# A change to a kernel

A Trainium2 kernel in raw Bass. Each change is traced through the code before it is run; then its result is given, and at the end why.

## The inputs

From the reference program:

~~~python
kernel_name = 'mk_hybrid_d1_jaxref_r8_64bb93'
~~~

The reference program's inputs, by name, type and shape:

~~~text
L0_attn_a_x: float32 [8, 512, 128]
L0_attn_a_Wq: float32 [128, 128]
L0_attn_a_Wk: float32 [128, 128]
L0_attn_a_Wv: float32 [128, 128]
L0_attn_a_Wb: float32 [16, 128]
L0_attn_a_Wo: float32 [128, 128]
L0_attn_a_conv_q: float32 [128, 4]
L0_attn_a_conv_k: float32 [128, 4]
L0_attn_a_conv_v: float32 [128, 4]
L0_attn_a_o_norm_w: float32 [8]
L0_attn_b_Wq: float32 [128, 128]
L0_attn_b_Wk: float32 [128, 128]
L0_attn_b_Wv: float32 [128, 128]
L0_attn_b_Wo: float32 [128, 128]
L0_attn_b_bo: float32 [128]
L0_ffn_Wg: float32 [128, 8]
L0_ffn_W1: float32 [8, 128, 256]
L0_ffn_W2: float32 [8, 256, 128]
~~~

## The kernel

This version passes the check below. Parts that the changes do not touch are left out, as marked.

~~~python
from contextlib import ExitStack
import concourse.bass as bass
from concourse import mybir
F32 = mybir.dt.float32
F32R = mybir.dt.float32r
ALU = mybir.AluOpType
ACT = mybir.ActivationFunctionType
AX_X = mybir.AxisListType.X
B, L, D = 8, 512, 128
H, HD = 16, 8
KC = 4
E, FF = 8, 256
EV = E // 2
CH = 64
NCH = L // CH
NT = B * CH
J = NT // 128
BS = 4
NB = CH // BS
O_GROUPS = ((0, 6), (6, 12), (12, NB))
PAIRS = BS * (BS - 1) // 2
FC = FF // 128
HV = HD + 1
# ... lines 24 to 26 left out
def due(count):
    return not isinstance(count, int) or count > 0
def held(eng, count):
    return count if isinstance(count, int) else eng.snap(eng.to_reg(count))
def bc(ap, axis, n):
    ap = ap.unsqueeze(axis)
    shape = list(ap.shape)
    shape[axis] = n
    return ap.to_broadcast(shape)
def build(nc, d, out):
    with ExitStack() as ctx:
        def sb(name, shape, dtype=F32):
            return ctx.enter_context(nc.sbuf_tensor(name, shape, dtype))
        def sem(name):
            return ctx.enter_context(nc.semaphore(name))
# ... lines 42 to 48 stand in the diff
        wtap_h = sb("wtap_h", [128, 3 * KC + 1, D], F32R)
        wtap_l = sb("wtap_l", [128, 3 * KC + 1, D], F32R)
# ... lines 51 to 60 left out
        w2 = sb("w2", [128, E, FC, D])
# ... lines 62 to 83 left out
        pin = sb("pin", [128, 2, HD, CH])
# ... lines 85 to 87 left out
        wv = sb("wv", [128, 2 * HD, CH])
# ... lines 89 to 92 left out
        prod = prod_mem[:].rearrange("p (n m e j) -> p n m e j", n=NB, m=HD, e=HV)
# ... lines 94 to 96 left out
        hist = hist_mem[:].rearrange("p (n m d s) -> p n m d s", n=NB + 1, m=HD, d=HD)
# ... lines 98 to 113 left out
        xf = sb("xf", [128, J, D])
        xfT = sb("xfT", [128, NT])
# ... lines 116 to 123 stand in the diff
        pick = sb("pick", [128, J, E])
        psum = sb("psum", [128, J])
        rsum = sb("rsum", [128, J])
        gate = sb("gate", [128, J, E])
        gate_now = sb("gate_now", [128, J, E])
# ... lines 129 to 150 left out
        lin_at = [slice(oq_size + NT * k, oq_size + NT * (k + 1)) for k in range(3)]
        lin = oq_mem[:, lin_at[0]].rearrange("p (j d) -> p j d", j=J)
        linT = oq_mem[:, lin_at[1]]
# ... lines 154 to 161 stand in the diff
        s_beta = nc.dram_tensor("s_beta", [NCH, B, H, CH], F32, kind="Internal").ap()
        s_o = nc.dram_tensor("s_o", [B, H, HD, CH], F32, kind="Internal").ap()
# ... lines 164 to 175 left out
        beta_ready, silu_ready = sem("beta_ready"), sem("silu_ready")
        squared, norms, norm_max = sem("squared"), sem("norms"), sem("norm_max")
# ... lines 178 to 184 stand in the diff
        o_squared, o_norms, o_log = sem("o_squared"), sem("o_norms"), sem("o_log")
        o_rnorm, on_ready, o_projected = sem("o_rnorm"), sem("on_ready"), sem("o_projected")
# ... lines 187 to 190 left out
        routed, route, lsub_ready = sem("routed"), sem("route"), sem("lsub_ready")
        pexp_ready, gate_ready, gate_taken = sem("pexp_ready"), sem("gate_ready"), sem("gate_taken")
        z_ready, hid_ready, y_part = sem("z_ready"), sem("hid_ready"), sem("y_part")
        even_scaled, odd_scaled = sem("even_scaled"), sem("odd_scaled")
        added, odd_added = sem("added"), sem("odd_added")
# ... lines 196 to 204 left out
        x3_ready = sem("x3_ready")
        psum_inv = sem("psum_inv")
# ... lines 207 to 223 stand in the diff
        @block.sync
        def _(sp):
            def load_x(c):
                taken = held(sp, J * c)
                sp.wait_ge(go, 1)
                if due(taken):
                    sp.wait_ge(xn_ready, taken)
                sp.dma_start(x_in[:].rearrange("p j d -> p (j d)"), d["x"][c]).then_inc(x_loaded, 16)
            def pairs_out(c):
# ... lines 233 to 238 left out
                    sp.dma_start(s_qkv[c, z].rearrange("b p t -> p b t"),
                                 qkv[:, z, :].rearrange("p (b t) -> p b t", b=B)).then_inc(qkv_stored, 16)
# ... lines 241 to 251 stand in the diff
                                 s_qkv[c, z + 1].rearrange("b (h d) t -> (b h) (d t)", h=H)).then_inc(kv_loaded, 16)
                sp.dma_start(beta_p[:], s_beta[c].rearrange("b h t -> (b h) t")).then_inc(kv_loaded, 16)
            def q_in(c):
                last, matched, stored = held(sp, c), held(sp, 3 * c), held(sp, 16 * 4 * (c + 1))
                sp.wait_ge(go, 1)
                sp.wait_ge(qkv_stored, stored)
                if due(last):
                    sp.wait_ge(q_turned, last)
                    sp.wait_ge(qk_products, matched)
                sp.dma_start(q_p[:].rearrange("p d t -> p (d t)"),
                             s_qkv[c, 0].rearrange("b (h d) t -> (b h) (d t)", h=H)).then_inc(q_loaded, 16)
            def heads_out(c):
                last, this, stored = held(sp, c), held(sp, NG * (c + 1)), held(sp, 16 * (c + 1))
# ... lines 265 to 270 left out
                sp.wait_ge(o_stored, stored)
# ... lines 272 to 284 left out
            def load_mid(c):
                last, stored = held(sp, c), held(sp, 16 * (c + 1))
# ... lines 287 to 349 left out
        def _(pool):
# ... lines 351 to 362 left out
            tt = nc.gpsimd.tensor_tensor
            keys, values = wv[:, 0:HD], wv[:, HD:2 * HD]
            by_step = wv[:].rearrange("p f (n j) -> p f j n", j=BS)
            k_step = pin[:, 0].rearrange("p d (n j) -> p d j n", j=BS)
            q_step = q_p[:].rearrange("p d (n j) -> p d j n", j=BS)
            turned = q_t[:].rearrange("p (n j) d -> p n j d", j=BS)
            def delta_keys(c):
# ... lines 370 to 376 stand in the diff
                    last = tt(kk[:, :, FIRST[i]:FIRST[i + 1]], by_step[:, 0:HD, i + 1:], bc(k_step[:, :, i], 2, BS - 1 - i),
                              ALU.mult)
                    last.then_inc(pre, 1)
                tt(values, pin[:, 1], bc(beta_p[:], 1, HD), ALU.mult).then_inc(pre, 1)
            def delta_solve(c):
                base = PRE_OPS * c + 2 + BS - 1
                pool.wait_ge(kdot_ready, c + 1)
                for i in range(BS - 1):
                    part = wv_part[:, :, 0:BS - 1 - i]
                    pool.wait_ge(pre, base + 2 * i)
                    tt(part, bc(by_step[:, :, i], 2, BS - 1 - i), bc(kdot[:, FIRST[i]:FIRST[i + 1]], 1, 2 * HD), ALU.mult
                       ).then_inc(pre, 1)
                    pool.wait_ge(pre, base + 2 * i + 1)
                    tt(by_step[:, :, i + 1:], by_step[:, :, i + 1:], part, ALU.subtract).then_inc(pre, 1)
            def delta_queries(c):
# ... lines 392 to 395 left out
                tt(qk[:, :, 0], q_step[:, :, 0], k_step[:, :, 0], ALU.mult).then_inc(qk_products, 1)
                tt(qk[:, :, 1:3], bc(q_step[:, :, 1], 2, 2), k_step[:, :, 2:4], ALU.mult).then_inc(qk_products, 1)
                tt(qk[:, :, 3], q_step[:, :, 2], k_step[:, :, 3], ALU.mult).then_inc(qk_products, 1)
            def delta_outputs(c, g):
                first, end = O_GROUPS[g]
                n, at = slice(first, end), GROUP_OPS * (NG * c + g)
# ... lines 402 to 432 left out
            def step1(i, ahead=True, moe=True):
                if ahead:
                    delta_keys(i + 1)
                if not moe:
                    delta_outputs(i, 0)
                if ahead:
                    delta_solve(i + 1)
                if moe:
                    delta_outputs(i, 0)
                    moe_add(i - 2, 3)
                if ahead:
                    delta_queries(i + 1)
                delta_outputs(i, 1)
                if moe:
                    moe_add(i - 2, 5)
                    moe_finish(i - 2)
                delta_outputs(i, 2)
# ... lines 450 to 466 left out
        def _(act):
            def norm_rows(src, dst, neg_mean, square_sum, rstd, c, mean_ready, centred, squared, log, ready, done):
# ... lines 469 to 479 left out
                nc.scalar.activation(rstd[:], square_sum[:], ACT.Ln, bias=eps_ln[:], scale=1.0 / D).then_inc(log, 1)
                act.wait_ge(log, c + 1)
                nc.scalar.activation(rstd[:], rstd[:], ACT.Exp, scale=-0.5).then_inc(ready, 1)
                act.wait_ge(ready, c + 1)
                for j in range(J):
                    nc.scalar.activation(dst[:, j], dst[:, j], ACT.Copy, scale=rstd[:, j:j + 1]).then_inc(done, 1)
# ... lines 486 to 493 left out
            def lin_rstd(c):
# ... lines 495 to 497 left out
                nc.scalar.activation(rstd[:], rstd[:], ACT.Exp, scale=-0.5).then_inc(rstd_ready, 1)
            def delta_turn(c):
                act.wait_ge(q_loaded, 16 * (c + 1))
# ... lines 501 to 506 stand in the diff
                    act.wait_ge(projected, 4 * c)
                if not first:
                    for x in (xnT_h, xnT_l):
                        nc.scalar.copy(x[:, :, 0:KC - 1], x[:, :, CH:CH + KC - 1]).then_inc(halo_kept, 1)
                    act.wait_ge(halo_kept, 2 * c)
                nc.scalar.copy(xnT_h[:, :, KC - 1:], bank[:, tb, :].rearrange("p (b t) -> p b t", b=B)
                               ).then_inc(xnT_ready, 1)
            def prep_sigmoid(c, z):
                src = bank[:, (QB, KB, QB)[z], :]
                act.wait_ge(projected, 4 * c + z + 1)
                nc.scalar.activation(sig[:, z], src, ACT.Exp, scale=-1.0).then_inc(sig_exp, 1)
                act.wait_ge(sig_exp, 3 * c + z + 1)
                nc.scalar.activation(sig[:, z], sig[:, z], ACT.Ln, bias=one_col[:]).then_inc(sig_log, 1)
                act.wait_ge(sig_log, 3 * c + z + 1)
                nc.scalar.activation(sig[:, z], sig[:, z], ACT.Exp, scale=-1.0).then_inc(sig_ready, 1)
            def prep_beta(c):
# ... lines 523 to 525 left out
                nc.scalar.activation(beta_T[:], bank[0:H, KB, :], ACT.Exp, scale=-1.0).then_inc(beta_exp, 1)
# ... lines 527 to 529 left out
                nc.scalar.activation(beta_T[:], beta_T[:], ACT.Exp, scale=-1.0).then_inc(beta_ready, 1)
# ... lines 531 to 558 left out
            def moe_exp(n):
                act.wait_ge(lsub_ready, n + 1)
                nc.scalar.activation(pexp[:].rearrange("p j e -> p (j e)"), lsub[:].rearrange("p j e -> p (j e)"),
                                     ACT.Exp).then_inc(pexp_ready, 1)
            def moe_split(n):
                act.wait_ge(xfT_ready, n + 1)
                if due(FC * E * n):
                    act.wait_ge(z_ready, FC * E * n)
                nc.scalar.copy(xT_h[:], xfT[:]).then_inc(xT_ready, 1)
            def moe_expert(n, e):
                if due(E * n + e - 1):
                    act.wait_ge(y_part, E * n + e - 1)
                for f in range(FC):
                    act.wait_ge(z_ready, FC * (E * n + e) + f + 1)
                    nc.scalar.activation(hid[:, e % 2, f], bank[:, ZB + f, :], ACT.Relu).then_inc(hid_ready, 1)
# ... lines 574 to 579 left out
            def moe_scale(n, e, wide=True):
                act.wait_ge(y_part, E * n + e + 1)
                if e < 2:
                    act.wait_ge(gate_taken, n + 1)
                if e % 2 == 0:
                    if due(EV * n + e // 2):
                        act.wait_ge(added, EV * n + e // 2)
# ... lines 587 to 589 left out
                elif e > 3:
                    act.wait_ge(odd_added, EV * n + e // 2 - 1)
                for j in range(J):
                    last = nc.scalar.activation((x_odd if e == 1 else y_odd if e % 2 else y_even)[:, j],
# ... lines 594 to 615 stand in the diff
                if moe:
                    moe_expert(n, 3)
# ... lines 618 to 644 stand in the diff
                    prep_norm(c)
            def lin_xT(c):
# ... lines 647 to 649 left out
                nc.scalar.copy(linT, bank[:, TB, :]).then_inc(xnT_ready, 1)
# ... lines 651 to 669 left out
            def lin_outT(c):
                act.wait_ge(lin_transposed, c + 1)
                nc.scalar.copy(linT, bank[:, MB, :]).then_inc(linT_ready, 1)
# ... lines 673 to 677 left out
            nc.scalar.copy(wtap_h[:], wtap).then_inc(taps_split, 1)
# ... lines 679 to 685 left out
            prep_xnT(1, tb=TB)
            prep_norm(0)
            for z in range(3):
                prep_sigmoid(1, z)
            prep_beta(1)
            prep_square(1)
# ... lines 692 to 704 stand in the diff
                moe_scale(n - 1, 7)
                if lin:
                    lin_v(i)
                moe_expert(n, 1)
# ... lines 709 to 734 left out
                if pre:
                    lin_exp(i + 1)
                if lin:
                    moe_exp(n + 1)
                else:
                    moe_scale(n, 7)
# ... lines 741 to 747 stand in the diff
            moe_scale(n, 0)
            moe_scale(n, 1)
            moe_expert(n, 3)
            lin_xT(0)
            moe_scale(n, 2)
            moe_expert(n, 4)
# ... lines 754 to 773 left out
        def _(pe):
# ... lines 775 to 789 left out
            def prep_project(c, z):
                if z == 0:
                    pe.wait_ge(xnT_ready, c + 1)
                    pe.wait_ge(xnT_rest, c + 1)
                if z < 2:
                    if due(c):
                        pe.wait_ge(qk_ready, 2 * c)
                else:
                    pe.wait_ge(silu_ready, 3 * c + 1)
                split_matmul(bank[:, (QB, KB, QB)[z], :],
                             [(KC * z + k, slice(k, k + CH)) for k in range(KC)]).then_inc(projected, 1)
            def prep_beta(c):
                pe.wait_ge(silu_ready, 3 * c + 2)
                split_matmul(bank[:, KB, :], [(3 * KC, slice(KC - 1, KC - 1 + CH))]).then_inc(projected, 1)
# ... lines 804 to 810 left out
            def out_norms(c):
                pe.wait_ge(o_squared, c + 1)
                if due(c):
# ... lines 814 to 819 stand in the diff
                for j in range(J):
                    last = nc.tensor.matmul(bank[:, MB, 128 * j:128 * j + 128], on[:, 128 * j:128 * j + 128], wo_n[:],
# ... lines 822 to 834 left out
            def moe_up(n, e):
                if e == 0:
                    pe.wait_ge(xT_ready, n + 1)
                    pe.wait_ge(xT_rest, n + 1)
                for f in range(FC):
                    if due(FC * (E * n + e - 1) + f + 1):
                        pe.wait_ge(hid_ready, FC * (E * n + e - 1) + f + 1)
                    part = slice(128 * f, 128 * f + 128)
                    nc.tensor.matmul(bank[:, ZB + f, :], w1_h[:, e, part], xT_h[:], start=True, stop=False)
                    nc.tensor.matmul(bank[:, ZB + f, :], w1_h[:, e, part], xT_l[:], start=False, stop=False)
                    nc.tensor.matmul(bank[:, ZB + f, :], w1_l[:, e, part], xT_h[:], start=False, stop=True
                                     ).then_inc(z_ready, 1)
            def moe_down(n, e, wide=True, first=False):
                pe.wait_ge(hid_ready, FC * (E * n + e + 1))
                if e % 2 == 0 and wide and not first:
                    pe.wait_ge(even_scaled, scaled_even(n) + e // 2)
                elif e % 2 == 0:
                    if due(EV * n + e // 2):
                        pe.wait_ge(odd_scaled, EV * n + e // 2)
                elif not wide:
                    pe.wait_ge(added, EV * n + e // 2 + 1)
                elif first:
                    pe.wait_ge(step, 4 * NB * NCH)
                elif due(EV * n + e // 2):
                    pe.wait_ge(odd_scaled, EV * n + e // 2)
                for j in range(J):
                    tokens = slice(128 * j, 128 * j + 128)
                    for f in range(FC):
                        last = nc.tensor.matmul(bank[:, y_bank(e, wide), tokens], hid[:, e % 2, f, tokens], w2[:, e, f],
                                                start=(f == 0), stop=(f == FC - 1))
                last.then_inc(y_part, 1)
            def moe_expert(n, e, wide=True, first=False):
                moe_up(n, e)
                if e >= 1:
# ... lines 869 to 896 stand in the diff
                if moe:
# ... lines 898 to 907 stand in the diff
                    moe_down(n, E - 1, wide=False)
# ... lines 909 to 911 left out
            prep_transpose(0, tb=TB)
# ... lines 913 to 931 left out
            def lin_project(c):
# ... lines 933 to 938 left out
                for b in range(B):
                    for par in range(2):
                        last = nc.tensor.matmul(bank[64 * par:64 * par + 64, TB, 64 * b:64 * b + 64],
                                                linT[:, CH * b:CH * b + CH], wv_b[:, par], start=True, stop=True)
                last.then_inc(v_projected, 1)
# ... lines 944 to 949 stand in the diff
                    for q in range(4):
                        b = 4 * half + q
                        last = nc.tensor.transpose(bank[:, (MB, TB)[half], 128 * q:128 * q + 128],
                                                   phi_k[:, b].rearrange("p r t -> p (r t)"), ident[:])
                    last.then_inc(k_transposed, 1)
            def lin_scores(c, j):
                if j == 0:
                    taken = held(pe, c + 1)
                    pe.wait_ge(go, 1)
                    pe.wait_ge(qbd_ready, taken)
# ... lines 960 to 1079 left out
        def _(dve):
            tt, ts, stt, red = (nc.vector.tensor_tensor, nc.vector.tensor_scalar, nc.vector.scalar_tensor_tensor,
# ... lines 1082 to 1090 left out
            def normed(dst, src, mvt, r, j, done):
                ts(dst[:, j], src[:, j], mvt[:, j, 0:1], r[:, j:j + 1], ALU.subtract, ALU.mult).then_inc(done, 1)
# ... lines 1093 to 1096 left out
            def prep_silu(c, z):
                dve.wait_ge(sig_ready, 3 * c + z + 1)
                if z == 0:
                    if due(16 * 4 * c):
                        dve.wait_ge(qkv_stored, 16 * 4 * c)
                tt(qkv[:, z], bank[:, (QB, KB, QB)[z], :], sig[:, z], ALU.mult).then_inc(silu_ready, 1)
            def prep_qk(c):
                dve.wait_ge(norm_ready, c + 1)
# ... lines 1105 to 1138 stand in the diff
            def delta_kdot(c):
                dve.wait_ge(pre, PRE_OPS * c + BS)
                red(kdot[:], kk[:].rearrange("p d k n -> p k n d"), AX_X, ALU.add).then_inc(kdot_ready, 1)
            def delta_qdot(c):
                dve.wait_ge(qk_products, 3 * (c + 1))
                red(qdot[:, 0], qk[:, :, 0].rearrange("p d n -> p n d"), AX_X, ALU.add).then_inc(qdot_ready, 1)
                red(qdot[:, 1:], qk[:, :, 1:].rearrange("p d k n -> p k n d"), AX_X, ALU.add).then_inc(qdot_plain, 1)
            def delta_qdot_sign(c):
                dve.wait_ge(qdot_plain, c + 1)
                ts(qdot[:, 1:], qdot[:, 1:], -1.0, None, ALU.mult).then_inc(qdot_ready, 1)
            def delta_sum(c, g):
                first, end = O_GROUPS[g]
                dve.wait_ge(o_part, GROUP_OPS * (NG * c + g + 1))
# ... lines 1152 to 1155 left out
                red(o_p[:, :, BS * first:BS * end].rearrange("p m t -> p t m"),
                    oq_mem[:, oq_size * (g % 2):oq_size * (g % 2) + (end - first) * BS * HD * (HD + 1)].rearrange(
                        "p (t m d) -> p t m d", m=HD, d=HD + 1), AX_X, ALU.add).then_inc(o_summed, 1)
            def out_on(c):
                dve.wait_ge(o_rnorm, c + 1)
                tt(on[:], o_T[:], bank[:, MB, :], ALU.mult).then_inc(on_ready, 1)
            def out_residual(c):
                dve.wait_ge(o_projected, c + 1)
                dve.wait_ge(xr_loaded, 16 * (c + 1))
                tt(x_r[:], x_r[:], bank[:, MB, :].rearrange("p (j d) -> p j d", j=J), ALU.add).then_inc(xr_ready, 1)
# ... lines 1166 to 1171 left out
            def moe_logits(n):
                dve.wait_ge(routed, n + 1)
                lp = bank[:, MB, 0:J * E].rearrange("p (j e) -> p j e", j=J)
                nc.vector.tensor_copy(logit[:], lp).then_inc(route, 1)
                red(lmax[:], lp, AX_X, ALU.max).then_inc(route, 1)
# ... lines 1177 to 1207 stand in the diff
                moe_ties(n)
                moe_ranks(n)
            def moe_gate(n):
                moe_pick(n)
                moe_pick_sum(n)
                moe_pick_inverse(n)
                moe_weights(n)
# ... lines 1215 to 1234 stand in the diff
                last.then_inc(added, 1)
            def moe_add(n, e, src=x2):
                dve.wait_ge(even_scaled, scaled_even(n) + e // 2 + 1)
                if e:
                    dve.wait_ge(added, EV * n + e // 2)
                elif due(EV * n):
                    dve.wait_ge(odd_added, EV * n)
                tt(x2[:], y_even[:], src if src is x3 else src[:], ALU.add).then_inc(added, 1)
            dve.wait_ge(prep_loaded, 16 * PREP_W)
            tt(wtap[:, 0:3 * KC].rearrange("p (z k) f -> p z k f", k=KC), bc(wqkv[:], 2, KC),
               wtap[:, 0:3 * KC].rearrange("p (z k) f -> p z k f", k=KC), ALU.mult).then_inc(taps_scaled, 1)
            dve.wait_ge(pool_ready, POOL_ALL)
            dve.wait_ge(taps_split, 1)
            tt(wtap_l[:], wtap, wtap_h[:].bitcast(F32), ALU.subtract).then_inc(taps_split, 1)
            def between(i, blk, gap, prep, out, moe, ahead):
# ... lines 1250 to 1303 stand in the diff
                    delta_products(i, blk, first)
                    between(i, blk, 0, prep, out, moe, ahead)
                    delta_u(i, blk)
                    between(i, blk, 1, prep, out, moe, ahead)
                    delta_outer(i, blk)
                    between(i, blk, 2, prep, out, moe, ahead)
                    delta_state(i, blk)
                    between(i, blk, 3, prep, out, moe, ahead)
# ... lines 1312 to 1321 left out
            tt(w1_l[:], w1, w1_h[:].bitcast(F32), ALU.subtract).then_inc(w1_split, 1)
            ts(wo_n[:], wo_a[:], onorm[:], None, ALU.mult).then_inc(taps_ready, 1)
# ... lines 1324 to 1354 left out
            def lin_att(c, j):
# ... lines 1356 to 1358 left out
                tt(att[:, j % 2].rearrange("p r b i t -> p (r b i) t"),
                   bank[:, QB:QB + 2, :].rearrange("p r (n t) -> p (r n) t", t=CH),
                   bc(causal[:], 1, 16), ALU.mult).then_inc(att_ready, 1)
            def lin_out(c, j):
                dve.wait_ge(numer, J * c + j + 1)
                src = bank[:, (TB, MB)[j % 2], 0:H * HV].rearrange("p (h e) -> p h e", h=H)
                ts(den[:, j], src[:, :, HD], LIN_EPS, None, ALU.add).then_inc(den_ready, 1)
# ... lines 1366 to 1370 left out
            def lin_state(c):
                dve.wait_ge(state_parts, c + 1)
                for k in range(3):
                    nb = min(3, B - 3 * k)
                    tt(dstate[:, 3 * k:3 * k + nb].rearrange("p b h e -> p b (h e)"),
                       bank[:, k, 0:nb * H * HV].rearrange("p (b f) -> p b f", b=nb),
                       bc(state_mask[:].rearrange("p h e -> p (h e)"), 1, nb), ALU.mult).then_inc(state_masked, 1)
                dve.wait_ge(state_masked, 3 * (c + 1))
                tt(state[:], state[:], dstate, ALU.add).then_inc(state_ready, 1)
            def lin_residual(c):
                dve.wait_ge(lin_projected, c + 1)
                dve.wait_ge(kept, c + 1)
                if due(c):
                    dve.wait_ge(added, EV * (NCH + c - 1) + 1)
                tt(x3, x_keep[:], bank[:, MB, :].rearrange("p (j d) -> p j d", j=J), ALU.add).then_inc(x3_ready, 1)
                dve.wait_ge(x3_ready, c + 1)
                stats(x3, bn6f, mvf, bnf_done, mvf_ready, c)
            def lin_keep(c):
                if due(c):
                    dve.wait_ge(x3_ready, c)
# ... lines 1391 to 1397 stand in the diff
                if lin:
# ... lines 1399 to 1429 left out
                if pre:
                    lin_phi(i + 1)
# ... lines 1432 to 1440 stand in the diff
            lin_keep(0)
# ... lines 1442 to 1458 left out
def kernel(**inputs):
# ... lines 1460 to 1470 left out
    arrays = {
# ... lines 1472 to 1476 left out
        "onorm": np.tile(a("attn_a_o_norm_w"), H)[:, None],
# ... lines 1478 to 1480 left out
        "bo_rows": np.broadcast_to(a("attn_b_bo")[None], (128, D)),
        "wg": a("ffn_Wg"),
        "w1": a("ffn_W1").transpose(1, 0, 2),
        "w2": a("ffn_W2").reshape(E, FC, 128, D).transpose(2, 0, 1, 3),
# ... lines 1485 to 1491 stand in the diff
    arrays = {k: np.ascontiguousarray(v) for k, v in arrays.items()}
# ... lines 1493 to 1500 left out
~~~

## The check

Each version is built for the chip and then run in the instruction-level simulator with its race detector on. The run must end, and the outputs must be finite and agree with the reference within bounds. A version can fail by a data race, a semaphore race, a deadlock, NaN or inf, wrong values, a read of memory that it has not written, or a refusal by the build. The simulator fills memory that was never written with NaN and refuses most reads of bytes that still belong to an earlier tile. The race detector takes semaphore waits and drains, with what follows from them, as order. Queue order serves between TensorE's matmuls and transposes, except in the row-tile case below; on another engine it does not order a compute instruction's write after an earlier compute instruction's read, whatever the distance. It also counts as data races, when nothing orders them, two engines on one PSUM bank and 32-partition quadrant, reads included; two matmuls from different row tiles of one tiling mode into one bank and quadrant; and two Pool instructions in which different Q7 cores both read or both write the same 16 partitions, the cores being counted from each operand's start partition. A wait on an engine's compute instruction covers its earlier compute instructions. Most reads of SBUF or PSUM bytes last written under another tensor's name are refused, padding included.

## Change 1, to the kernel above

~~~diff
--- before.py
+++ after.py
@@ -42,7 +42,6 @@
         ident = sb("ident", [128, 128])
         ones_block = sb("ones_block", [128, 128])
         causal = sb("causal", [128, CH])
-        lower = sb("lower", [128, E, E])
         state_mask = sb("state_mask", [128, H, HV])
         head_mask = sb("head_mask", [128, HD])
         wqkv = sb("wqkv", [128, 3, D])
@@ -116,8 +115,9 @@
         logit = sb("logit", [128, J, E])
         lmax = sb("lmax", [128, J])
         lsub = sb("lsub", [128, J, E])
-        beaten = sb("beaten", [128, J, E, 2, E])
-        above, same = beaten[:, :, :, 0], beaten[:, :, :, 1]
+        beaten = sb("beaten", [128, J, E * E + E])
+        above = beaten[:, :, 0:E * E].rearrange("p j (e f) -> p j e f", e=E)
+        beside = beaten[:].rearrange("p j (b k) -> p j b k", b=EV)[:, :, :, E]
         rank = sb("rank", [128, J, E])
         chosen = sb("chosen", [128, J, E])
         pexp = sb("pexp", [128, J, E])
@@ -154,8 +154,8 @@
         x3 = oq_mem[:, lin_at[2]].rearrange("p (j d) -> p j d", j=J)
         bank = ctx.enter_context(nc.psum_tensor("bank", [128, 8, 512], F32))
         TB, QB, KB, MB, XB, ZB, YB = 0, 1, 2, 3, 4, 5, 7
-        k_now = bank[:, TB, :].rearrange("p (d t) -> p d t", d=HD)
-        nw = bank[:, YB, :].rearrange("p (d t) -> p d t", d=HD)
+        nw, k_now = [[bank[:, at, HD * CH // 2 * part:HD * CH // 2 * (part + 1)].rearrange("p (d t) -> p d t", d=HD)
+                      for at in (TB, YB)] for part in range(2)]
         def y_bank(e, wide):
             return YB if wide and e % 2 else XB
         s_qkv = nc.dram_tensor("s_qkv", [NCH, 3, B, D, CH], F32, kind="Internal").ap()
@@ -178,7 +178,7 @@
         norm_log, norm_ready, qk_ready = sem("norm_log"), sem("norm_ready"), sem("qk_ready")
         qkv_stored, kv_loaded, q_loaded = sem("qkv_stored"), sem("kv_loaded"), sem("q_loaded")
         pre, kdot_ready, q_turned = sem("pre"), sem("kdot_ready"), sem("q_turned")
-        taken, step, o_part = sem("taken"), sem("step"), sem("o_part")
+        taken, staged, step, o_part = sem("taken"), sem("staged"), sem("step"), sem("o_part")
         qk_products, qdot_plain, qdot_ready = sem("qk_products"), sem("qdot_plain"), sem("qdot_ready")
         oq_cleared, o_summed = sem("oq_cleared"), sem("o_summed")
         o_stored, o_loaded = sem("o_stored"), sem("o_loaded")
@@ -207,17 +207,17 @@
         WEIGHTS = [(ident[:], d["ident"]), (wqkv[:], d["wqkv"]), (wtap[:, 0:3 * KC], d["conv"]), (wtap[:, 3 * KC], d["wbeta"]),
                    (ones_block[:], d["ones_block"]),
                    (w1, d["w1"]), (wo_a[:], d["wo_a"]), (onorm[:], d["onorm"]), (wg[:], d["wg"]),
-                   (lower[:], d["lower"]), (w2[:], d["w2"]), (causal[:], d["causal"]),
+                   (w2[:], d["w2"]), (causal[:], d["causal"]),
                    (state_mask[:], d["state_mask"]), (head_mask[:], d["head_mask"]), (wqk_b[:], d["wqk_b"]),
                    (wv_b[:], d["wv_b"]), (wo_b[:], d["wo_b"]), (bo_rows[:], d["bo_rows"])]
         PREP_W = 5
         POOL_ALL = 10
-        TAKES = 4
+        HALF = CH // 2
         FIRST = [i * (BS - 1) - i * (i - 1) // 2 for i in range(BS)]
         PRE_OPS = 2 + (BS - 1) + 2 * (BS - 1)
         GROUP_OPS = BS + 5
         NG = len(O_GROUPS)
-        ROUTE_OPS = 8
+        ROUTE_OPS = 10
         def scaled_even(n):
             return EV * (n - NCH + 2)
         block = ctx.enter_context(nc.Block())
@@ -241,11 +241,11 @@
                 sp.dma_start(s_beta[c].rearrange("b h t -> h b t"),
                              beta_T[:].rearrange("h (b t) -> h b t", b=B)).then_inc(qkv_stored, 16)
             def pairs_in(c):
-                stored, last, matched = held(sp, 16 * 4 * (c + 1)), held(sp, TAKES * c), held(sp, 3 * c)
+                stored, last, matched = held(sp, 16 * 4 * (c + 1)), held(sp, 6 * c), held(sp, 3 * c)
                 sp.wait_ge(go, 1)
                 sp.wait_ge(qkv_stored, stored)
                 if due(last):
-                    sp.wait_ge(taken, last)
+                    sp.wait_ge(staged, last)
                     sp.wait_ge(qk_products, matched)
                 for z in range(2):
                     sp.dma_start(pin[:, z].rearrange("p d t -> p (d t)"),
@@ -370,7 +370,7 @@
                 base = PRE_OPS * c
                 pool.wait_ge(kv_loaded, 16 * 3 * (c + 1))
                 if due(c):
-                    pool.wait_ge(taken, TAKES * c)
+                    pool.wait_ge(staged, 6 * c)
                 tt(keys, pin[:, 0], bc(beta_p[:], 1, HD), ALU.mult).then_inc(pre, 1)
                 pool.wait_ge(pre, base + 1)
                 for i in range(BS - 1):
@@ -501,6 +501,20 @@
                 if due(c):
                     act.wait_ge(o_part, NG * GROUP_OPS * c)
                 nc.scalar.copy(q_t[:].rearrange("p t d -> p d t"), q_p[:]).then_inc(q_turned, 1)
+            def delta_stage(c, late):
+                if late:
+                    if due(c):
+                        act.wait_ge(step, 4 * NB * c - 1)
+                else:
+                    act.wait_ge(pre, PRE_OPS * (c + 1))
+                    if due(c):
+                        act.wait_ge(step, 4 * (NB * c - NB // 2) - 1)
+                t = slice(HALF * late, HALF * late + HALF)
+                n = slice(NB // 2 * late, NB // 2 * late + NB // 2)
+                nc.scalar.activation(nw[late], wv[:, 0:HD, t], ACT.Copy, scale=-1.0).then_inc(staged, 1)
+                nc.scalar.copy(k_now[late], pin[:, 0, :, t]).then_inc(staged, 1)
+                nc.scalar.copy(prod[:, n, :, HD].rearrange("p n m j -> p m n j"),
+                               wv[:, HD:2 * HD, t].rearrange("p m (n j) -> p m n j", j=BS)).then_inc(staged, 1)
             def prep_xnT(c, first=False, tb=KB):
                 act.wait_ge(xn_transposed, c + 1)
                 if due(4 * c):
@@ -594,22 +608,24 @@
                                                 bank[:, y_bank(e, wide), 128 * j:128 * j + 128], ACT.Copy,
                                                 scale=gate_now[:, j, e:e + 1])
                 last.then_inc((even_scaled, odd_scaled)[e % 2], 1)
-            def step1(i, prep=True, out=True, moe=True, tail=True):
+            def step1(i, prep=True, out=True, moe=True, tail=True, ahead=True):
                 c, o, n = i + 2, i - 1, i - 2
                 if moe:
                     moe_expert(n, 0)
                     if tail:
                         moe_scale(n - 1, 7, wide=False)
-                    moe_exp(n)
                     moe_expert(n, 1)
                 if prep:
                     prep_xn(c)
+                delta_stage(i, True)
                 if moe:
                     moe_expert(n, 2)
                 if prep:
                     prep_xnT(c)
                 if moe:
                     moe_scale(n, 1, wide=False)
+                if prep:
+                    prep_sigmoid(c, 0)
                 if out:
                     out_square(o)
                 delta_turn(i)
@@ -618,27 +634,29 @@
                 if out:
                     out_norm(o)
                 if prep:
-                    prep_sigmoid(c, 0)
+                    prep_sigmoid(c, 1)
                 if moe:
                     moe_expert(n, 4)
                     moe_scale(n, 3, wide=False)
-                if prep:
-                    prep_sigmoid(c, 1)
-                if moe:
-                    moe_expert(n, 5)
                 if out:
                     moe_xf(o)
                 if moe:
+                    moe_expert(n, 5)
+                if prep:
+                    prep_sigmoid(c, 2)
+                if ahead:
+                    delta_stage(i + 1, False)
+                if moe:
                     moe_expert(n, 6)
                     moe_scale(n, 5, wide=False)
-                if prep:
-                    prep_sigmoid(c, 2)
                 if out:
                     moe_xfT(o)
                     moe_split(o)
                 if prep:
                     prep_square(c)
                     prep_beta(c)
+                if out:
+                    moe_exp(o)
                 if moe:
                     moe_expert(n, 7)
                 if prep:
@@ -692,13 +710,14 @@
             act.wait_ge(w_loaded, 16 * (len(WEIGHTS) - PREP_W))
             nc.scalar.copy(w1_h[:], w1).then_inc(w1_split, 1)
             prep_norm(1)
+            delta_stage(0, False)
             step1(0, out=False, moe=False)
             step1(1, moe=False)
             step1(2, tail=False)
             with act.Fori(3, NCH - 2) as i:
                 step1(i)
             step1(NCH - 2, prep=False)
-            step1(NCH - 1, prep=False)
+            step1(NCH - 1, prep=False, ahead=False)
             def step2(i, lin=True, pre=True):
                 n = NCH + i - 1
                 moe_expert(n, 0)
@@ -741,7 +760,6 @@
             o, n = NCH - 1, NCH - 2
             moe_expert(n, 0)
             moe_scale(n - 1, 7, wide=False)
-            moe_exp(n)
             moe_expert(n, 1)
             lin_rstd(0)
             moe_expert(n, 2)
@@ -814,6 +832,7 @@
                     pe.wait_ge(routed, c)
                 if due(c):
                     pe.wait_ge(lsub_ready, c)
+                    pe.wait_ge(route, ROUTE_OPS * (c - 1) + 7)
                 nc.tensor.matmul(bank[:, MB, :], ones_block[:], osq[:], start=True, stop=True).then_inc(o_norms, 1)
             def out_project(c):
                 pe.wait_ge(on_ready, c + 1)
@@ -869,28 +888,29 @@
                     moe_down(n, e - 1, wide, first and e <= 2)
             def step1(i, prep=True, out=True, moe=True):
                 c, o, n = i + 2, i - 1, i - 2
-                for e in range(3):
-                    if moe:
-                        moe_expert(n, e, wide=False)
+                if moe:
+                    moe_expert(n, 0, wide=False)
+                    moe_expert(n, 1, wide=False)
+                    moe_up(n, 2)
                 if prep:
                     prep_transpose(c)
+                    prep_project(c, 0)
+                if moe:
+                    moe_down(n, 1, wide=False)
                 if out:
                     out_norms(o)
                 if moe:
                     moe_expert(n, 3, wide=False)
                 if prep:
-                    prep_project(c, 0)
-                if moe:
-                    moe_expert(n, 4, wide=False)
+                    prep_project(c, 1)
                 if out:
                     out_project(o)
-                if prep:
-                    prep_project(c, 1)
-                if moe:
-                    moe_expert(n, 5, wide=False)
+                if moe:
+                    moe_expert(n, 4, wide=False)
                 if prep:
                     prep_project(c, 2)
                 if moe:
+                    moe_expert(n, 5, wide=False)
                     moe_up(n, 6)
                 if out:
                     moe_transpose(o)
@@ -898,10 +918,10 @@
                     moe_down(n, 5, wide=False)
                 if prep:
                     prep_beta(c)
-                if moe:
-                    moe_expert(n, 7, wide=False)
                 if out:
                     moe_route(o)
+                if moe:
+                    moe_expert(n, 7, wide=False)
                 if prep:
                     prep_norms(c)
                 if moe:
@@ -944,6 +964,7 @@
             def lin_ktok(c):
                 pe.wait_ge(phi_ready, 3 * c + 2)
                 pe.wait_ge(lsub_ready, NCH + c)
+                pe.wait_ge(route, ROUTE_OPS * (NCH + c - 1) + 7)
                 for half in range(2):
                     if half == 1:
                         pe.wait_ge(v_ready, 2 * (c + 1))
@@ -1105,34 +1126,33 @@
                 stt(qkv[:, 0], qkv[:, 0], QSCALE, bank[:, QB, :], ALU.mult, ALU.mult).then_inc(qk_ready, 1)
                 tt(qkv[:, 1], qkv[:, 1], bank[:, KB, :], ALU.mult).then_inc(qk_ready, 1)
             def delta_take(c, first=False):
-                dve.wait_ge(pre, PRE_OPS * (c + 1))
-                if not first:
-                    dve.wait_ge(step, 4 * NB * c)
-                red(prod[:, :, :, HD].rearrange("p n m j -> p m n j"),
-                    wv[:, HD:2 * HD].rearrange("p m (n j) -> p m n j", j=BS).unsqueeze(4), AX_X, ALU.add).then_inc(taken, 1)
-                ts(nw, wv[:, 0:HD], -1.0, None, ALU.mult).then_inc(taken, 1)
                 if first:
                     nc.vector.memset(hist[:, 0, :, :, BS], 0.0).then_inc(taken, 1)
                 else:
+                    dve.wait_ge(step, 4 * NB * c)
                     dve.wait_ge(o_part, GROUP_OPS * (NG * (c - 1) + 1))
                     red(hist[:, 0, :, :, BS], hist[:, NB, :, :, BS].unsqueeze(3), AX_X, ALU.add).then_inc(taken, 1)
-                nc.vector.tensor_copy(k_now, pin[:, 0]).then_inc(taken, 1)
-                dve.wait_ge(taken, TAKES * (c + 1))
+                dve.wait_ge(taken, c + 1)
             def delta_products(c, n, first=False):
-                t = slice(BS * n, BS * n + BS)
+                t = slice(BS * (n % (NB // 2)), BS * (n % (NB // 2)) + BS)
                 for g, (begin, _) in enumerate(O_GROUPS):
                     if g and n == begin - 1 and not first:
                         dve.wait_ge(o_part, GROUP_OPS * (NG * (c - 1) + g + 1))
                 if n:
                     dve.wait_ge(step, 4 * (NB * c + n))
-                tt(prod[:, n, :, 0:HD], bc(hist[:, n, :, :, BS], 3, BS), bc(nw[:, :, t], 1, HD),
+                if n in (0, NB // 2):
+                    dve.wait_ge(staged, 6 * c + (5 if n else 2))
+                tt(prod[:, n, :, 0:HD], bc(hist[:, n, :, :, BS], 3, BS), bc(nw[2 * n // NB][:, :, t], 1, HD),
                    ALU.mult).then_inc(step, 1)
             def delta_u(c, n):
                 dve.wait_ge(step, 4 * (NB * c + n) + 1)
+                if n in (0, NB // 2):
+                    dve.wait_ge(staged, 6 * c + (6 if n else 3))
                 red(u[:, n], prod[:, n].rearrange("p m e j -> p m j e"), AX_X, ALU.add).then_inc(step, 1)
             def delta_outer(c, n):
+                t = slice(BS * (n % (NB // 2)), BS * (n % (NB // 2)) + BS)
                 dve.wait_ge(step, 4 * (NB * c + n) + 2)
-                tt(hist[:, n, :, :, 0:BS], bc(u[:, n], 2, HD), bc(k_now[:, :, BS * n:BS * n + BS], 1, HD), ALU.mult).then_inc(step, 1)
+                tt(hist[:, n, :, :, 0:BS], bc(u[:, n], 2, HD), bc(k_now[2 * n // NB][:, :, t], 1, HD), ALU.mult).then_inc(step, 1)
             def delta_state(c, n):
                 dve.wait_ge(step, 4 * (NB * c + n) + 3)
                 red(hist[:, n + 1, :, :, BS], hist[:, n], AX_X, ALU.add).then_inc(step, 1)
@@ -1177,31 +1197,38 @@
             def moe_above(n):
                 dve.wait_ge(route, ROUTE_OPS * n + 2)
                 lp = bank[:, MB, 0:J * E].rearrange("p (j e) -> p j e", j=J)
-                other, own = bc(logit[:], 2, E), bc(lp, 3, E)
-                tt(above, other, own, ALU.is_gt).then_inc(route, 1)
-                tt(same, other, own, ALU.is_equal).then_inc(route, 1)
+                tt(above, bc(logit[:], 2, E), bc(lp, 3, E), ALU.is_gt).then_inc(route, 1)
                 tt(lsub[:], lp, bc(lmax[:], 2, E), ALU.subtract).then_inc(lsub_ready, 1)
             def moe_ties(n):
-                dve.wait_ge(route, ROUTE_OPS * n + 4)
-                tt(same, same, bc(lower[:], 1, J), ALU.mult).then_inc(route, 1)
+                dve.wait_ge(route, ROUTE_OPS * n + 3)
+                lp = bank[:, MB, 0:J * E].rearrange("p (j e) -> p j e", j=J)
+                tt(above[:, :, 4:8, 0:4], bc(logit[:, :, 0:4], 2, 4), bc(lp[:, :, 4:8], 3, 4), ALU.is_ge).then_inc(route, 1)
+                for b in (0, 4):
+                    tt(above[:, :, b + 2:b + 4, b:b + 2], bc(logit[:, :, b:b + 2], 2, 2), bc(lp[:, :, b + 2:b + 4], 3, 2),
+                       ALU.is_ge).then_inc(route, 1)
+                tt(beside, logit[:, :, 0::2], lp[:, :, 1::2], ALU.is_ge).then_inc(route, 1)
             def moe_ranks(n):
-                dve.wait_ge(route, ROUTE_OPS * n + 5)
-                red(rank[:], beaten[:].rearrange("p j e k f -> p j e (k f)"), AX_X, ALU.add).then_inc(route, 1)
+                dve.wait_ge(route, ROUTE_OPS * n + 7)
+                red(rank[:], above, AX_X, ALU.add).then_inc(route, 1)
             def moe_pick(n):
                 dve.wait_ge(pexp_ready, n + 1)
-                dve.wait_ge(route, ROUTE_OPS * n + 6)
+                dve.wait_ge(route, ROUTE_OPS * n + 8)
                 stt(pick[:], rank[:], 1.5, pexp[:], ALU.is_lt, ALU.mult).then_inc(route, 1)
             def moe_pick_sum(n):
-                dve.wait_ge(route, ROUTE_OPS * n + 7)
+                dve.wait_ge(route, ROUTE_OPS * n + 9)
                 red(psum[:], pick[:], AX_X, ALU.add).then_inc(route, 1)
             def moe_pick_inverse(n):
-                dve.wait_ge(route, ROUTE_OPS * n + 8)
+                dve.wait_ge(route, ROUTE_OPS * n + 10)
                 nc.vector.reciprocal(rsum[:], psum[:]).then_inc(psum_inv, 1)
             def moe_weights(n):
                 dve.wait_ge(psum_inv, n + 1)
-                if due(n):
-                    dve.wait_ge(gate_taken, n)
+                dve.wait_ge(gate_taken, n)
                 tt(gate[:], pick[:], bc(rsum[:], 2, E), ALU.mult).then_inc(gate_ready, 1)
+            def moe_weights_now(n):
+                dve.wait_ge(psum_inv, n + 1)
+                if due(EV * n):
+                    dve.wait_ge(odd_scaled, EV * n)
+                tt(gate_now[:], pick[:], bc(rsum[:], 2, E), ALU.mult).then_inc(gate_taken, 1)
             def moe_rank(n):
                 moe_logits(n)
                 moe_above(n)
@@ -1215,20 +1242,20 @@
             def moe_split(n):
                 dve.wait_ge(xT_ready, n + 1)
                 tt(xT_l[:], xfT[:], xT_h[:].bitcast(F32), ALU.subtract).then_inc(xT_rest, 1)
-            def moe_take(n, late=False):
-                dve.wait_ge(gate_ready, n + 1)
-                if due(EV * n):
-                    dve.wait_ge(odd_scaled, EV * n)
-                if late:
-                    dve.wait_ge(even_scaled, scaled_even(n))
+            def moe_take(n):
+                dve.wait_ge(gate_ready, n - NCH + 2)
+                dve.wait_ge(odd_scaled, EV * n)
+                dve.wait_ge(even_scaled, scaled_even(n))
                 nc.vector.tensor_copy(gate_now[:], gate[:]).then_inc(gate_taken, 1)
                 dve.wait_ge(gate_taken, n + 1)
             def moe_mix(n, e):
                 dve.wait_ge(y_part, E * n + e + 1)
                 if e:
                     dve.wait_ge(added, EV * n + e // 2)
-                elif due(EV * n):
-                    dve.wait_ge(odd_added, EV * n)
+                else:
+                    dve.wait_ge(gate_taken, n + 1)
+                    if due(EV * n):
+                        dve.wait_ge(odd_added, EV * n)
                 for j in range(J):
                     last = stt(x2[:, j], bank[:, XB, 128 * j:128 * j + 128], gate_now[:, j, e:e + 1],
                                (x2 if e else x_r)[:, j], ALU.mult, ALU.add)
@@ -1250,54 +1277,50 @@
                 c, o, n = i + 2, i - 1, i - 2
                 at = (blk, gap)
                 if prep:
-                    if at == (3, 2):
+                    if at == (1, 3):
                         prep_xnT_rest(c)
-                    elif out and at in ((7, 0), (9, 2), (13, 2)):
-                        prep_silu(c, (7, 9, 13).index(blk))
-                    elif not out and at in ((5, 2), (8, 0), (10, 0)):
-                        prep_silu(c, (5, 8, 10).index(blk))
+                    elif at in ((5, 0), (7, 3), (11, 0)):
+                        prep_silu(c, (5, 7, 11).index(blk))
                     elif at == (15, 3):
                         prep_qk(c)
                 if moe:
-                    if at == (0, 0):
-                        moe_ranks(n)
-                    elif at == (0, 1):
-                        moe_pick(n)
-                    elif at == (0, 2):
-                        moe_pick_sum(n)
-                    elif at == (0, 3):
-                        moe_pick_inverse(n)
-                    elif at == (1, 0):
-                        moe_weights(n)
-                    elif at == (1, 1):
-                        moe_take(n)
-                    elif at in ((2, 2), (6, 0), (9, 0), (14, 1)):
-                        moe_mix(n, 2 * (2, 6, 9, 14).index(blk))
-                if ahead and at == ((5, 0) if moe else (8, 2)):
+                    if at == (0, 3):
+                        moe_weights_now(n)
+                    elif at in ((1, 0), (6, 1), (10, 1), (14, 0)):
+                        moe_mix(n, 2 * (1, 6, 10, 14).index(blk))
+                if ahead and at == (4, 2):
                     delta_kdot(i + 1)
-                if at == (4, 2):
+                if at == (3, 0):
                     delta_qdot(i)
-                elif at == (4, 3):
+                elif at == (3, 1):
                     delta_qdot_sign(i)
-                elif at == (13, 0):
+                elif at == (12, 0):
                     delta_sum(i, 0)
                 if out:
-                    if at == (1, 3):
+                    if at == (1, 2):
                         delta_sum(o, 1)
-                    elif at == (2, 0):
+                    elif at == (2, 1):
                         delta_sum(o, 2)
                     elif at == (5, 2):
                         out_on(o)
-                    elif at == (7, 2):
+                    elif at == (7, 1):
                         out_residual(o)
+                    elif at == (12, 3):
+                        moe_split(o)
+                    elif at == (13, 2):
+                        moe_logits(o)
+                    elif at == (13, 3):
+                        moe_above(o)
+                    elif at == (14, 1):
+                        moe_ties(o)
                     elif at == (14, 3):
-                        moe_split(o)
+                        moe_ranks(o)
+                    elif at == (15, 0):
+                        moe_pick(o)
                     elif at == (15, 1):
-                        moe_logits(o)
+                        moe_pick_sum(o)
                     elif at == (15, 2):
-                        moe_above(o)
-                    elif at == (15, 3):
-                        moe_ties(o)
+                        moe_pick_inverse(o)
             def step1(i, prep=True, out=True, moe=True, ahead=True, first=False):
                 delta_take(i, first)
                 for blk in range(NB):
@@ -1391,7 +1414,7 @@
                 tt(x_keep[:], x_b[:], bc(bo_rows[:], 1, J), ALU.add).then_inc(kept, 1)
             def step2(i, lin=True, pre=True, src=x3):
                 n = NCH + i - 1
-                moe_take(n, late=True)
+                moe_take(n)
                 if lin:
                     lin_att(i, 0)
                 moe_add(n, 0, src)
@@ -1432,9 +1455,7 @@
                 if lin:
                     moe_gate(n + 1)
             o, n = NCH - 1, NCH - 2
-            moe_ranks(n)
-            moe_gate(n)
-            moe_take(n)
+            moe_weights_now(n)
             lin_pre(0)
             delta_sum(o, 1)
             lin_xn(0)
@@ -1485,7 +1506,6 @@
         "ident": np.eye(128, dtype=f),
         "ones_block": (p[:, None] // HD == p[None] // HD).astype(f),
         "causal": (p[:, None] % CH <= np.arange(CH)[None]).astype(f),
-        "lower": np.broadcast_to((np.arange(E)[None] < np.arange(E)[:, None]).astype(f), (128, E, E)),
         "state_mask": np.broadcast_to((p[:, None, None] // HD == np.arange(H)[None, :, None]), (128, H, HV)).astype(f),
         "head_mask": (p[:, None] // HD % HD == np.arange(HD)[None]).astype(f),
     }
~~~

### Trace

1. Hunks in order.
- `lower` goes; `beaten` becomes [128,J,72] with views `above` and `beside`.
- `nw`/`k_now` become two lists over halves of banks TB (0) and YB (7). New semaphore `staged`. `ROUTE_OPS` 8 to 10.
- `pairs_in` and `delta_keys` wait on `staged`, 6c.
- ACT gains `delta_stage` (writes TB or YB, and `prod[..., HD]`). ACT step1 is reordered, and `moe_exp(o)` moves one step earlier.
- PE: an added `route` wait in `out_norms` and `lin_ktok`; step1 reordered.
- DVE: `delta_take` shrinks, products/u wait on `staged`, ties are rewritten, `moe_weights_now` is new, `between` is rescheduled, the tail is changed.
- The `lower` array goes from the host.

2. The lists. For part 0 the comprehension gives [TB cols 0:256, YB cols 0:256] = `nw`; part 1 gives cols 256:512 of each = `k_now`. So `nw[0]`,`k_now[0]` are both in TB and `nw[1]`,`k_now[1]` both in YB. Index `2 * n // NB` is 0 for n=0..7 and 1 for 8..15; t is taken modulo 8. Each is 8*32 fp32 = 256 columns. Right.

3. Does ACT write a bank that DVE still reads? Late stage of c waits `step` 64c-1, the outer of block 15 of c-1, the last YB reader. Early stage of i+1 waits 64(i+1)-33 = 64i+31, the outer of block 7, the last TB reader. The `prod` u-column reader has step count 64c-2 or 64i+30, covered. In the other direction, DVE waits 6c+2 before block 0, 6c+5 before block 8, and 6c+3/6c+6 before u. Early increments are 6c+1..3 and late ones 6c+4..6. Each count is exact; closed.

4. Chunk 0: `delta_stage(0, False)` writes TB, where `prep_xnT(1, tb=TB)` read and the DVE rest pass may read. ACT then ran `prep_sigmoid(1, z)`, which waits `projected`; PE waited `xnT_rest` before that, so the DVE read is ordered. YB has no printed earlier user.

5. Sources. `wv` is complete at `pre` 11(c+1): 1+3+1+6 = 11 ops. The late half follows the early stage on ACT, and that stage held the wait. Overwriters `delta_keys(c+1)` and `pairs_in(c+1)` wait `staged` 6(c+1). `kdot` lost the `pre` wait of `delta_take`, yet DVE's `staged` wait follows ACT's `pre` wait, so the order stands by chain.

6. Could `prod` share bytes with start-up weights? `w1` is used without `[:]`, so it is a view; its memory is in left-out lines. ACT now writes `prod` for chunk 0 where DVE did. Deciding lines are not printed; no finding.

7. Ties. `above` index is 8e+f. `is_ge` rewrites e 4..7 with f 0..3 (16 pairs), (2,3)x(0,1), (6,7)x(4,5) (8 pairs), and `beside` at 18b+8 = 8, 26, 44, 62, which are (1,0),(3,2),(5,4),(7,6). The total of 28 is all f<e. The writes are disjoint and wait for `above` (route 10n+3). Pad 64..71 is never read. Every op has one PSUM input, as the Trainium skill's PSUM page requires of VectorE.

8. Route counts: logits 2, above 3, ties 7, ranks 8, pick 9, sum 10. Ranks wait 7, pick 8, sum 9, reciprocal 10. The last MB read is now ties, not `lsub`. PE's `out_norms(o)` waits 10(o-1)+7 and `lin_ktok(c)` waits 10(7+c)+7. Both are ties of the previous routing, so the bank is free.

9. Overwrites on DVE. `logit`: ranks' own wait at 7 covers its readers. `pexp` by ACT: pick_sum waited 9 before the next `lsub_ready`. `pick` and `rsum` at block 15 against `moe_weights_now` at (0,3): `moe_mix(n, 0)` waits `gate_taken` n+1. `gate_now` against the readers of n-1: `odd_scaled` 4n covers ACT. The mix (n-1,6) is covered because down(n-1,7) waited `added` 4n before `odd_scaled` could rise.

10. Gate tail. `moe_weights_now` runs for n=0..6, giving `gate_taken` 7. `moe_weights(7)` waits 7 and makes `gate_ready` 1; `moe_take(7)` waits 7-8+2 = 1. The last step2 uses the same pattern. `moe_exp(6)` now happens in step1(7), so the removed tail call balances.

11. Deadlock, step i, n=i-2. PE: up0, up1, down0 (`odd_scaled` 4n from ACT scale(n-1,7)), up2, transpose, project 0, which waits xnT_rest at DVE (1,3). DVE before that needs y_part 8n+1 = down0, already issued. ACT expert 2 needs the same, then `prep_xnT`. Then down1 waits `added` 4n+1 from (1,0). It advances.

12. Further on: down3 waits `added` 4n+2 from (6,1), which needs down2. `out_project` needs (5,2). project 2 needs silu 0 at (5,0), and ACT's sigmoid 0 is earlier. `moe_xf` needs (7,1). The early stage needs block 7 and Pool's solve, which needs kdot at (4,2). That needs keys(i+1), which need the late stage of i, placed early on ACT. down5 needs mix 4 at (10,1). No cycle.

13. Does `moe_route(o)` before expert 7 lock with ACT `moe_split(o)`, which waits `z_ready` 16o, i.e. up7? Route's result needs xfT, made by `moe_xfT` ahead of that wait. PE then issues up7, needing only relu 6, also ahead. Then `moe_exp(o)` waits lsub at (13,3). DVE's (12,3) needs `xT_ready`, now available. Pick at (15,0) gets pexp before `prep_norm`. No cycle.

14. `delta_qdot` at (3,0) overwrites qdot read by outputs(i-1): `delta_sum(o, 2)` at (2,1) waits all groups of i-1. For i=0 there is no reader. Closed.

15. `pairs_in` now depends on ACT's late stage, behind `prep_xn(i+2)`. Whether SP issues load_x(i+2) before it is in left-out lines; nothing printed shows the reverse.

16. Weighing: no printed line leaves a fault. The riskiest new access is ACT writing TB/YB and `prod` beside DVE's recurrence, closed by the `step` waits 64c-1 and 64i+31. Left-out aliasing and SP order leave some doubt. The forecast is a pass.

Verdict before the run: it passes the check (chance of passing: 75 in 100).

### Result

The version passed the check.

## Why change 1 passed

A near version failed with a data race:

~~~text
PsumBankConflict: PSUM bank conflict (core 0): PE WRITE(bank) and the earlier DVE READ(bank) both use PSUM bank 3, partitions 0-31, and nothing orders them: the earlier instruction is DVE instruction #875 and engine PE is only synchronized with DVE instructions through #871.
Prior Instruction I-6896 : DVE TensorTensor out=[dt.float32@beaten_set+8:[[288, 128], [18, 16]]] in=[dt.float32@logit_set:[[32, 128], [2, 16]], dt.float32@bank_set+1537:[[4096, 128], [2, 16]]] op=AluOpType.is_ge  update:S[route]++1
[cut]
~~~

From that version to this one:

~~~diff
--- before.py
+++ after.py
@@ -833,4 +833,5 @@
                 if due(c):
                     pe.wait_ge(lsub_ready, c)
+                    pe.wait_ge(route, ROUTE_OPS * (c - 1) + 7)
                 nc.tensor.matmul(bank[:, MB, :], ones_block[:], osq[:], start=True, stop=True).then_inc(o_norms, 1)
             def out_project(c):
@@ -964,4 +965,5 @@
                 pe.wait_ge(phi_ready, 3 * c + 2)
                 pe.wait_ge(lsub_ready, NCH + c)
+                pe.wait_ge(route, ROUTE_OPS * (NCH + c - 1) + 7)
                 for half in range(2):
                     if half == 1:
~~~

The easiest break is the new last reader of bank MB. Before the change, `moe_above` made the last reads of the routing logits, so PE's wait on `lsub_ready` freed the bank. The change adds four `is_ge` operations in `moe_ties` after `lsub`, each reading `lp`, a view of `bank[:, MB, ...]`. The checker's rule is that two engines on one PSUM bank and quadrant need an order; the Trainium skill's PSUM page also calls such overlap a hardware error.

The near version lacked the two `route` waits. Its message puts the read at `beaten_set+8`, step 18, and `bank_set+1537`: that is `beside`, column 1 of bank 3. DVE #875 is that operation. Where `moe_rank` runs `moe_above` and `moe_ties` back to back, counting back over the four ties makes #871 `lsub`, exactly how far PE was synchronized; in `between` other DVE operations stand between the two.

`ROUTE_OPS * (c - 1) + 7` and `ROUTE_OPS * (NCH + c - 1) + 7` count two logits operations, one `above` and four ties, so they cover `beside`.

The message does not name the PE function. `lin_ktok` is likely: in `out_norms`, `o_squared` probably already follows a later `delta_sum` of DVE through the head store and load, whose lines are partly left out.

Elsewhere, `staged` with the `step` counts 64c-1 and 64i+31 orders ACT's staging against DVE.

The trace in hindsight. Step 8 decided it: it saw that the last MB read moved from `lsub` to the ties and recounted both new waits, 10(o-1)+7 and 10(7+c)+7. The near version's message confirms that reader and that count. Step 7's offset 8 with step 18 is the message's `beaten_set+8` pattern. Step 6 (`prod` against the start-up weights) and step 15 (the order of `load_x` on SP) rested on left-out lines; the pass settles both for the simulator's run. It also bears out the no-cycle findings of steps 11 to 13. Chip behaviour of the passing version: not run.

To carry over. When an operation that reads a PSUM bank is added after the one whose semaphore frees that bank, recount the wait of every later TensorE writer of the bank against the new last reader.
